# A change to a kernel

A Trainium2 kernel in Tile. Each change is traced through the code before it is run; then its result is given, and at the end why.

## The inputs

From the reference program:

~~~python
kernel_name = 'mk_prb_d1_jaxref_r8_3e673c'
~~~

The reference program's inputs, by name, type and shape:

~~~text
L0_attn_x: float32 [8, 512, 128]
L0_attn_ln_g: float32 [128]
L0_attn_ln_b: float32 [128]
L0_attn_combine_w: float32 [128, 256]
L0_attn_combine_b: float32 [128]
L0_attn_f_in_w: float32 [512, 128]
L0_attn_f_conv_w: float32 [256, 4]
L0_attn_f_conv_b: float32 [256]
L0_attn_f_x_w: float32 [40, 256]
L0_attn_f_dt_w: float32 [256, 8]
L0_attn_f_dt_b: float32 [256]
L0_attn_f_A_log: float32 [256, 16]
L0_attn_f_D: float32 [256]
L0_attn_f_out_w: float32 [128, 256]
L0_attn_b_in_w: float32 [512, 128]
L0_attn_b_conv_w: float32 [256, 4]
L0_attn_b_conv_b: float32 [256]
L0_attn_b_x_w: float32 [40, 256]
L0_attn_b_dt_w: float32 [256, 8]
L0_attn_b_dt_b: float32 [256]
L0_attn_b_A_log: float32 [256, 16]
L0_attn_b_D: float32 [256]
L0_attn_b_out_w: float32 [128, 256]
L0_ffn_router_w: float32 [8, 128]
L0_ffn_gate_w: float32 [8, 352, 128]
L0_ffn_up_w: float32 [8, 352, 128]
L0_ffn_down_w: float32 [8, 128, 352]
~~~

## The kernel

This version passes the check below. Parts that the changes do not touch are left out, as marked.

~~~python
from collections import defaultdict
from contextlib import ExitStack
from types import SimpleNamespace
import concourse.bass as bass
import concourse.tile as tile
from concourse import mybir
from concourse._compat import with_exitstack
from concourse.masks import make_identity
F32 = mybir.dt.float32
BF16 = mybir.dt.bfloat16
I32 = mybir.dt.int32
AF = mybir.ActivationFunctionType
ALU = mybir.AluOpType
AX = mybir.AxisListType
P = 128
EPS = 1e-5
DIRS = ("f", "b")
L, D, DI, R, NS, KC, E = 512, 128, 256, 8, 16, 4, 8
NH, NJ = DI // P, L // P
BY_ACT = (1, 3, 5, 7, 9, 11, 13, 15)
FIRST_BY_ACT = (3, 5, 7, 11, 13, 15)
LAST_BY_ACT, LAST_C = BY_ACT + (4, 6, 10, 12, 14), (11, 13, 15)
ROWS, ROW_C, ROW_DT = 3 * NS, 64, 96
NX = ROW_DT + R
def columns():
    at, n = {}, 0
# ... lines 27 to 38 left out
        at[k] = slice(n, n + w)
# ... lines 40 to 42 left out
def block_kernel(ctx: ExitStack, tc: tile.TileContext, a: dict, out: bass.AP):
    nc = tc.nc
    x = a["x"]
    NB = x.shape[0]
    NT = NB * NJ
    NC = a["expert_w"].shape[2] // (3 * P)
    NK = NT + E - 1
    PS = bass.MemoryType.PSUM
    def pool(name, bufs, **k):
        return ctx.enter_context(tc.tile_pool(name=name, bufs=bufs, **k))
    const, big, tmp = pool("const", 1), pool("big", 1), pool("tmp", 1)
    two, stp, rep, ffn = pool("two", 2), pool("stp", 4), pool("rep", 6), pool("ffn", 4)
    ps_y, ps_b = pool("ps_y", 1, space=PS), pool("ps_b", 4, space=PS)
    ps_mm = pool("ps_mm", 2, space=PS)
    dram = pool("dram", 1, space=bass.MemoryType.DRAM)
    def mm(shape, name):
        return ps_mm.tile(shape, F32, tag="mm", name=name)
    def term(shape, name):
        return ps_b.tile(shape, F32, tag="b", name=name)
    xt = big.tile([P, NT, D], F32, name="xt")
    at, width = columns()
    pk = const.tile([P, width], F32, name="pk")
    cuts = [0, at["f", "conv_w"].start, at["b", "in"].start, at["f", "out"].start, width]
    for b in range(NB):
        nc.sync.dma_start(
            xt[:, b * NJ : (b + 1) * NJ, :], x[b].rearrange("(j p) h -> p j h", p=P)
        )
    for lo, hi in zip(cuts, cuts[1:]):
        nc.scalar.dma_start(pk[:, lo:hi], a["pack"][:, lo:hi])
    def halves(k, n):
        return pk[:, at[k]].rearrange("p (h n) -> p h n", n=n)
    rout = pk[:, at["rout"]]
    comb = halves("comb", D)
    comb_b = pk[0:1, at["comb_b"]]
    w = {}
    for i, d in enumerate(DIRS):
        w[d, "in"] = pk[:, at[d, "in"]]
        w[d, "out"] = pk[:, at[d, "out"]]
        w[d, "dt"] = halves("dt", DI)[ROW_DT : NX + 1, i, :]
        for k, n in (("conv_w", KC), ("conv_b", 1), ("A_log", NS), ("D", 1), ("x", NX)):
            w[d, k] = halves((d, k), n)
    eps = const.tile([P, 1], F32, name="eps")
    nc.gpsimd.memset(eps, EPS)
    ident = const.tile([P, P], F32, name="ident")
    make_identity(nc, ident)
    exch = const.tile([P, P], F32, name="exch")
    nc.gpsimd.memset(exch, 0.0)
    nc.gpsimd.affine_select(
        out=exch, in_=exch, compare_op=ALU.not_equal, fill=1.0,
        base=-(P - 1), pattern=[[1, P]], channel_multiplier=1,
    )
    cdt = const.tile([P, L], F32, name="cdt")
    nc.gpsimd.memset(cdt[ROW_DT:], 1.0)
    before = const.tile([P, P], F32, name="before")
    nc.gpsimd.memset(before, 1.0)
    nc.gpsimd.affine_select(
        out=before, in_=before, compare_op=ALU.is_gt, fill=0.0,
        base=0, pattern=[[1, P]], channel_multiplier=-1,
    )
    ones = const.tile([P, P], F32, name="ones")
    nc.gpsimd.memset(ones, 1.0)
    ramp = const.tile([P, NK + 1], F32, name="ramp")
    nc.gpsimd.iota(
        ramp, pattern=[[1, NK + 1]], base=0, channel_multiplier=0,
        allow_small_or_imprecise_dtypes=True,
    )
    steps = const.tile([P, NT], F32, name="steps")
    nc.gpsimd.tensor_scalar_mul(steps, ramp[:, :NT], float(P))
    begins = const.tile([P, E], F32, name="begins")
    nc.gpsimd.memset(begins, 0.0)
    desc = const.tile([P, E], F32, name="desc")
    nc.gpsimd.iota(
        desc, pattern=[[-1, E]], base=E, channel_multiplier=0,
        allow_small_or_imprecise_dtypes=True,
    )
    sel = const.tile([ROWS, NS, P], BF16, name="sel")
    empty = const.tile([P, D + 1], F32, name="empty")
    nc.gpsimd.memset(empty, 0.0)
    nc.gpsimd.iota(
        empty[:, D:], pattern=[[0, 1]], base=NT * P, channel_multiplier=1,
        allow_small_or_imprecise_dtypes=True,
    )
    def weights(d):
        A = const.tile([P, NH, NS], F32, name=f"{d}_A")
        nc.scalar.activation(A, w[d, "A_log"], AF.Exp)
        nc.scalar.mul(A, A, -1.0)
        w[d, "A"] = A
        dd = const.tile([P, NH, P], F32, name=f"{d}_dd")
        for h in range(NH):
            nc.gpsimd.tensor_scalar_mul(dd[:, h, :], ident, w[d, "D"][:, h, :])
        w[d, "dd"] = dd
    def selector():
        nothing = const.tile([P, 1], F32, name="nothing")
        nc.vector.memset(nothing, 0.0)
        for k in range(3):
            nc.gpsimd.affine_select(
                out=sel,
                in_=sel if k else nothing[:ROWS].unsqueeze(2).to_broadcast([ROWS, NS, P]), compare_op=ALU.not_equal, fill=1.0,
                base=-k * NS, pattern=[[-1, NS], [0, P]], channel_multiplier=1,
            )
    def project_weights(d, di):
        mo = const.tile([P, NH, D], F32, name=f"{d}_mo")
        p = mm([P, NH, D], f"pm_{d}")
        for h in range(NH):
            nc.tensor.matmul(
                p[:, h, :], w[d, "out"][:, h * P : (h + 1) * P], comb[:, di, :],
                start=True, stop=True,
            )
        w[d, "mo"] = mo
        return lambda: nc.scalar.copy(mo, p)
    mv = const.tile([P, NT, 2], F32, name="mv")
    rs = const.tile([P, NT], F32, name="rs")
    rs2 = const.tile([P, NT], F32, name="rs2")
    var = const.tile([P, NT], F32, name="var")
    nw = const.tile([P, NT], F32, name="nw")
    xn = {}
    more = const.tile([P, NT], F32, name="more")
    less = const.tile([P, NT], F32, name="less")
    both = const.tile([P, NT], F32, name="both")
    off = const.tile([P, NT], F32, name="off")
    def stats(t):
        st = two.tile([P, 6], F32, tag="st", name=f"st_{t}", bufs=4)
        nc.vector.bn_stats(st, xt[:, t, :])
        nc.vector.bn_aggr(mv[:, t, :], st)
    def inverse_root(dst, src, bias):
        nc.scalar.activation(dst, src, AF.Ln, bias=bias)
        nc.scalar.activation(dst, dst, AF.Exp, scale=-0.5)
    def newton(eng, dst, src, tmp_):
        eng.tensor_mul(tmp_, dst, dst)
        eng.tensor_mul(tmp_, tmp_, src)
        eng.tensor_scalar(tmp_, tmp_, -0.5, 1.5, ALU.mult, ALU.add)
        eng.tensor_mul(dst, dst, tmp_)
    def roots(lo, hi):
        k = slice(lo, hi)
        eng = nc.gpsimd if lo else nc.vector
# ... lines 178 to 194 left out
    def first_norm(t):
        if t % 8 == 0:
            xn[t // 8] = ffn.tile([P, 8, D + 1], F32, tag="we", name=f"xn_{t}", bufs=5)
# ... lines 198 to 201 left out
        dst = xn[t // 8][:, t % 8, :D]
# ... lines 203 to 210 left out
    GROUP = 4
    M = {}
    def logits(b):
        if b == 0:
            room = ffn.tile([P, GROUP * NC * P], F32, tag="g", name="room", bufs=1)
# ... lines 216 to 225 left out
    def turned(b):
        M["xnT", b] = two.tile([P, L], F32, name=f"xnT_{b}", tag="xnT", bufs=1)
        nc.scalar.copy(M["xnT", b], M["pt", b])
    def logits_mm(b):
        p = M["pl", b] = mm([P, NJ, E], f"pl_{b}")
        for j in range(NJ):
            nc.tensor.matmul(
                p[:, j, :], M["xnT", b][:, j * P : (j + 1) * P], rout, start=True, stop=True
            )
    def logits_end(b):
        nc.scalar.copy(M["pl"][:, b * NJ : (b + 1) * NJ, :], M["pl", b])
    def arrange():
        pl = M["pl"]
        def largest(src):
            mx = mm([P, NT], "mx")
            nc.vector.tensor_reduce(mx, src, AX.X, ALU.max)
            return mx.unsqueeze(2).to_broadcast([P, NT, E])
# ... lines 243 to 267 left out
        count, tiles, ends = (small[:, i] for i in range(3))
# ... lines 269 to 283 left out
        whose = const.tile([P, NK + 1], F32, name="whose")
        nc.vector.tensor_reduce(whose, past, AX.X, ALU.add)
        M["whose"] = const.tile([P, NK + 1], I32, name="whose_i")
# ... lines 287 to 293 left out
        mx = const.tile([P, NT], F32, name="mx")
        nc.vector.tensor_reduce(mx, rank, AX.X, ALU.add)
        yield
        M["row"] = const.tile([P, NT], I32, name="row_i")
        nc.gpsimd.tensor_copy(M["row"], mx)
    sorted_in = dram.tile([NK * P, D + 1], F32, name="sorted_in")
    by_token = dram.tile([(NT + 1) * P, D], F32, name="by_token")
    def clear(k):
        n = min(GROUP, NK - k)
        nc.sync.dma_start(
            sorted_in[k * P : (k + n) * P, :].rearrange("(k p) h -> p k h", p=P),
            empty.unsqueeze(1).to_broadcast([P, n, D + 1]),
        )
    def scatter(t):
        i = nc.gpsimd.indirect_dma_start(
            sorted_in[:, :], bass.IndirectOffsetOnAxis(ap=M["row"][:, t : t + 1], axis=0),
            xn[t // 8][:, t % 8, :], None,
        )
        tc.add_to_no_dep_group("scatter", i.ins)
    T, G = {}, {}
    def expert_load(k):
        e = nc.sync.value_load(M["whose"][0:1, k : k + 1], min_val=0, max_val=E - 1)
        T[k] = ffn.tile([P, 3, NC, P], F32, tag="we", name=f"we_{k}", bufs=5)
        nc.sync.dma_start(
            T[k].rearrange("p g c i -> p (g c i)"),
            a["expert_w"][bass.ds(e, 1), :, :].rearrange("o p k -> p (o k)"),
        )
    def rows_of(ks, t):
        return t[ks[0] * P : (ks[-1] + 1) * P, :].rearrange("(k p) h -> p k h", p=P)
    def tokens_load(ks):
        t = G[ks[0], "x"] = ffn.tile(
            [P, GROUP, D + 1], F32, tag="xe", name=f"xe_{ks[0]}", bufs=1
        )
        nc.sync.dma_start(t[:, : len(ks), :], rows_of(ks, sorted_in))
    def expert_in(ks):
        p = G[ks[0], "p"] = mm([P, GROUP, P], f"pxe_{ks[0]}")
        for i in range(len(ks)):
            nc.tensor.transpose(p[:, i, :], G[ks[0], "x"][:, i, :D], ident)
    def expert_in_end(ks):
        t = ffn.tile([P, GROUP, P], F32, tag="xeT", name=f"xeT_{ks[0]}", bufs=1)
        nc.scalar.copy(t[:, : len(ks)], G[ks[0], "p"][:, : len(ks)])
        G[ks[0], "xT"] = t
        G[ks[0], "to"] = two.tile([P, GROUP], I32, tag="to", name=f"to_{ks[0]}")
        nc.gpsimd.tensor_copy(G[ks[0], "to"][:, : len(ks)], G[ks[0], "x"][:, : len(ks), D])
    def pieces(ks, b):
        return range(4 * b, min(4 * b + 4, len(ks) * NC))
    def expert_mm(ks, b, which):
        p = G[ks[0], which, b] = mm([P, 4, P], f"pg_{ks[0]}{which}{b}")
        for q in pieces(ks, b):
            i, c = divmod(q, NC)
            nc.tensor.matmul(
                p[:, q - 4 * b, :], T[ks[i]][:, which, c, :], G[ks[0], "xT"][:, i, :],
                start=True, stop=True,
            )
    def part_of_g(ks, b):
        q = pieces(ks, b)
        g = G[ks[0], "g"].rearrange("p k c i -> p (k c) i")
        return g[:, q[0] : q[-1] + 1], len(q)
    def expert_gate_end(ks, b):
        if b == 0:
            G[ks[0], "g"] = ffn.tile(
                [P, GROUP, NC, P], F32, tag="g", name=f"g_{ks[0]}", bufs=1
            )
        g, n = part_of_g(ks, b)
        nc.scalar.copy(g, G[ks[0], 0, b][:, :n])
    def expert_silu(ks):
        g = G[ks[0], "g"][:, : len(ks)]
        nc.scalar.activation(g, g, AF.Silu)
    def expert_up_end(ks, b):
        g, n = part_of_g(ks, b)
        nc.vector.tensor_mul(g, g, G[ks[0], 1, b][:, :n])
    def expert_down(ks, part):
        if part == 0:
            G[ks[0], "p"] = mm([P, GROUP, D], f"pde_{ks[0]}")
        p = G[ks[0], "p"]
        for i, k in list(enumerate(ks))[2 * part : 2 * part + 2]:
            for c in range(NC):
                nc.tensor.matmul(
                    p[:, i, :], G[ks[0], "g"][:, i, c, :], T[k][:, 2, c, :],
                    start=(c == 0), stop=(c == NC - 1),
                )
    def expert_down_end(ks):
        ye = ffn.tile([P, GROUP, D], F32, tag="ye", name=f"ye_{ks[0]}", bufs=1)
        nc.scalar.copy(ye[:, : len(ks)], G[ks[0], "p"][:, : len(ks)])
        G[ks[0], "y"] = ye
    def send(ks, i):
        d = nc.gpsimd.indirect_dma_start(
            by_token[:, :],
            bass.IndirectOffsetOnAxis(ap=G[ks[0], "to"][:, i : i + 1], axis=0),
            G[ks[0], "y"][:, i, :], None,
        )
        tc.add_to_no_dep_group("send", d.ins)
    def fetch(b):
        t = G["out", b] = ffn.tile(
            [P, NJ, D], F32, tag=("xe", "xeT", "ye")[b % 3], name=f"moe_{b}", bufs=1
        )
        nc.sync.dma_start(
            t, by_token[b * L : (b + 1) * L, :].rearrange("(j p) h -> p j h", p=P)
        )
    def fetch_end(b):
        xs = xt[:, b * NJ : (b + 1) * NJ, :]
        nc.gpsimd.tensor_add(xs, xs, G["out", b])
    units = [(b, d) for b in range(NB) for d in DIRS]
    S = {}
    C = [{} for _ in units]
    def prepare(v):
        b, d = units[v]
        eng = nc.gpsimd if v else nc.vector
        here = v in (1, 3, 4, 5)
        ends_log = v in (4, 5)
        bank = mm if v else term
        c = C[v]
        cw, cb = w[d, "conv_w"], w[d, "conv_b"]
        def norm():
            S[b] = tmp.tile([P, NJ, D], F32, tag="xm", name=f"xm_{b}")
            for j in range(NJ):
                t = b * NJ + j
                nc.scalar.activation(
                    S[b][:, j, :], xt[:, t, :], AF.Identity,
                    bias=off[:, t : t + 1], scale=both[:, t : t + 1],
                )
        def residual():
            for t in range(b * NJ, (b + 1) * NJ):
                nc.gpsimd.tensor_scalar(
                    xt[:, t, :], xt[:, t, :], more[:, t : t + 1], less[:, t : t + 1],
                    ALU.mult, ALU.add,
                )
        def turn():
            p = c["p"] = bank([P, L], f"ptm_{v}")
            for j in range(NJ):
                dst = p[:, j * P : (j + 1) * P]
                if d == "f":
                    nc.tensor.transpose(dst, S[b][:, j, :], ident)
                else:
                    nc.tensor.matmul(dst, S[b][:, NJ - 1 - j, :], exch, start=True, stop=True)
        def turn_end():
            c["xin"] = tmp.tile([P, L], F32, name=f"xin_{v}", tag="xin")
            nc.scalar.activation(
                c["xin"], c["p"], AF.Identity, bias=pk[:, at["ln_b"]], scale=pk[:, at["ln_g"]]
            )
        def inner(h):
            p = c["pi", h] = bank([P, L], f"pi_{v}{h}")
            nc.tensor.matmul(
                p, w[d, "in"][:, h * P : (h + 1) * P], c["xin"], start=True, stop=True
            )
        def inner_end(h):
            if h == 0:
                c["acc"] = tmp.tile([P, NH, L], F32, tag="q", name=f"acc_{v}")
            nc.scalar.activation(
                c["acc"][:, h, :], c["pi", h], AF.Identity,
                bias=cb[:, h, :], scale=cw[:, h, KC - 1 : KC],
            )
        def conv(hs=range(NH)):
            for k in range(1, KC):
                for h in hs:
                    nc.vector.scalar_tensor_tensor(
                        c["acc"][:, h, k:], c["pi", h][:, : L - k],
                        cw[:, h, KC - 1 - k : KC - k], c["acc"][:, h, k:], ALU.mult, ALU.add,
                    )
        def gates(k):
            p = c["pz", k] = bank([P, 2, DI], f"pz_{v}{k}")
            for j in range(2):
                t = (k * 2 + j) * P
                nc.tensor.matmul(
                    p[:, j, :], c["xin"][:, t : t + P], w[d, "in"][:, DI:],
                    start=True, stop=True,
                )
        def silu():
            c["z"] = two.tile([P, NJ, DI], F32, tag="z", name=f"z_{v}")
            c["u"] = two.tile([P, NH, L], F32, tag="u", name=f"u_{v}")
            for h in range(NH):
                nc.scalar.activation(c["u"][:, h, :], c["acc"][:, h, :], AF.Silu)
            for k in range(2):
                nc.scalar.activation(c["z"][:, 2 * k : 2 * k + 2, :], c["pz", k], AF.Silu)
        def after_silu():
            nc.scalar.preload_act_table_set("natural_log_exp_and_others")
        def proj():
            p = c["px"] = bank([P, L], f"px_{v}")
            for h in range(NH):
                nc.tensor.matmul(
                    p[:NX], w[d, "x"][:, h, :], c["u"][:, h, :],
                    start=(h == 0), stop=(h == NH - 1),
                )
        def tokens_b():
            p = c["pbt"] = bank([P, NJ, NS], f"pbt_{v}")
            for j in range(NJ):
                nc.tensor.transpose(
                    p[:, j, :], cdt[:NS, j * P : (j + 1) * P], ident[:NS, :NS]
                )
        def proj_end():
            nc.scalar.copy(cdt[:NX], c["px"][:NX])
            c["cd"] = dram.tile([NS, L], F32, tag="cd", name=f"cd_{v}", bufs=3)
            nc.sync.dma_start(c["cd"], cdt[ROW_C : ROW_C + NS])
            c["bc"] = two.tile([ROWS, L], BF16, tag="bc", name=f"bc_{v}")
            c["rest"] = tmp.tile([2 * NS, L], F32, tag="rest", name=f"rest_{v}")
            nc.scalar.copy(c["bc"], c["px"][:ROWS])
        def tokens_b_end():
            c["bt"] = two.tile([P, NJ, NS], F32, tag="bt", name=f"bt_{v}")
            nc.scalar.copy(c["bt"], c["pbt"])
        def split(k):
            m = (2 - k) * NS
            src = c["rest"] if k else cdt
            eng.tensor_sub(c["rest"][:m], src[:m], c["bc"][:m])
        def split_end(k):
            m = (2 - k) * NS
            nc.scalar.copy(c["bc"][:m], c["rest"][:m])
        def steps_of(h):
            p = c["pd", h] = bank([P, L], f"pd_{v}{h}")
            nc.tensor.matmul(
                p, w[d, "dt"][:, h * P : (h + 1) * P], cdt[ROW_DT : NX + 1],
                start=True, stop=True,
            )
        def size(h):
            if h == 0:
                c["q"] = tmp.tile([P, NH, L], F32, tag="q", name=f"q_{v}")
            nc.scalar.activation(c["q"][:, h, :], c["pd", h], AF.Abs)
        def powers(k=slice(0, NH)):
            if k.start == 0:
                c["ln"] = tmp.tile([P, NH, L], F32, tag="yt", name=f"ln_{v}")
            q = c["q"][:, k]
            nc.scalar.activation(q, q, AF.Exp, scale=-1.0)
            nc.scalar.activation(c["ln"][:, k], q, AF.Ln, bias=1.0)
        def lost(k=slice(0, NH)):
            if k.start == 0:
                c["w"] = tmp.tile([P, NH, L], F32, tag="w", name=f"w_{v}")
            if v == 0:
                nc.vector.tensor_scalar(
                    c["w"][:, k], c["q"][:, k], 1.0, 1.0, ALU.add, ALU.subtract
                )
            else:
                nc.vector.scalar_tensor_tensor(
                    c["w"], c["q"], 1.0,
                    c["one"].unsqueeze(2).to_broadcast([P, NH, L]), ALU.add, ALU.subtract,
                )
        def one():
            c["one"] = mm([P, 1], f"one_{v}")
            nc.tensor.matmul(c["one"], ones[0:1, :], ones[0:1, 0:1], start=True, stop=True)
        def log1p(k=slice(0, NH)):
            x, y = c["w"][:, k], c["ln"][:, k]
            eng.tensor_sub(x, c["q"][:, k], x)
            if not ends_log:
                eng.tensor_add(x, x, y)
        def delta(h):
            if h == 0:
                c["delta"] = two.tile([P, NH, L], F32, tag="delta", name=f"delta_{v}")
                c["du"] = two.tile([P, NH, L], F32, tag="du", name=f"du_{v}")
# ... lines 540 to 548 left out
        def times_u(h):
            if not here:
                eng.tensor_mul(c["du"][:, h, :], c["delta"][:, h, :], c["u"][:, h, :])
        def tokens_du(h):
            p = c["pdu", h] = mm([P, NJ, P], f"pdu_{v}{h}")
            for j in range(NJ):
                nc.tensor.transpose(
                    p[:, j, :], c["du"][:, h, j * P : (j + 1) * P], ident
                )
        def tokens_du_end(h):
            if h == 0:
                c["dut"] = two.tile([P, NJ, DI], F32, tag="dut", name=f"dut_{v}")
            nc.scalar.copy(c["dut"][:, :, h * P : (h + 1) * P], c["pdu", h])
        do = lambda f, *k: lambda: f(*k)
        if v == 0:
            return SimpleNamespace(**{
                k: f for k, f in locals().items() if callable(f)
            })
        first = [(-4 if v == 2 else -6, "ev2", norm), (0, "ev", residual)] if d == "f" else []
        return first + [
            (-1, "pe", turn), (0, "ev", turn_end),
            (0, "pe", do(inner, 0)), (0, "pe", do(inner, 1)),
            (1, "ev", do(inner_end, 0)), (1, "ev", do(inner_end, 1)),
            (2, "dv", conv),
            (2, "pe", do(gates, 0)), (2, "pe", do(gates, 1)),
            (3, "ev2", silu), (3, "ev2", after_silu),
            (4, "pe", proj), (5, "ev", proj_end),
            (5, "pe", tokens_b), (6, "ev", tokens_b_end),
            (6, "pe", do(steps_of, 0)), (6, "pe", do(steps_of, 1)),
            (7, "ev", do(size, 0)), (7, "ev", do(size, 1)),
            (6, "ev", do(split, 0)), (8, "ev2", do(split_end, 0)),
            (9, "ev2", do(split, 1)), (11, "ev2", do(split_end, 1)),
            (7, "ev", powers), (7, "pe0", one), (8, "dv", lost), (9, "ev", log1p),
            (10, "pe", do(steps_of, 0)), (11, "dv", do(delta, 0)),
            (11, "pe", do(steps_of, 1)), (12, "dv", do(delta, 1)),
            (12, "ev", do(times_u, 0)), (13, "ev", do(times_u, 1)),
            (12, "pe", do(tokens_du, 0)), (13, "ev", do(tokens_du_end, 0)),
            (13, "pe", do(tokens_du, 1)), (14, "ev", do(tokens_du_end, 1)),
        ]
    K = defaultdict(dict)
    NSTEP = len(units) * NS
    def part(s):
        u, n = divmod(s, NS)
        return units[u], n, C[u], K[s]
    def by_act(s):
        sets = {0: FIRST_BY_ACT, len(units) - 1: LAST_BY_ACT}
        return s % NS in sets.get(s // NS, BY_ACT)
    def c_in_psum(s):
        return s >= NSTEP - NS and s % NS in LAST_C
    def decay(s):
        if s >= NSTEP:
            return
        (b, d), n, c, k = part(s)
        k["dA"] = stp.tile([P, NH, L], F32, tag="dA", name=f"dA_{s}")
# ... lines 603 to 607 left out
        if c_in_psum(s):
            return
        k["cs"] = rep.tile([P, L], F32, tag="cs", name=f"cs_{s}")
        nc.sync.dma_start(k["cs"], c["cd"][n : n + 1, :].to_broadcast([P, L]))
    def scaled(s):
        if s >= NSTEP or not by_act(s):
            return
        _, n, c, k = part(s)
        k["dbt"] = two.tile([P, NJ, DI], F32, tag="dbt", name=f"dbt_{s}")
        for j in range(NJ):
            nc.scalar.activation(
                k["dbt"][:, j, :], c["dut"][:, j, :], AF.Copy,
                scale=c["bt"][:, j, n : n + 1],
            )
    def spread(s, h):
        if s >= NSTEP:
            return
        _, n, c, k = part(s)
        k["b", h] = ps_b.tile([P, L], F32, tag="b", name=f"b_{s}{h}")
        if by_act(s):
            for j in range(NJ):
                nc.tensor.transpose(
                    k["b", h][:, j * P : (j + 1) * P],
                    k["dbt"][:, j, h * P : (h + 1) * P], ident,
                )
        elif h == 0:
            nc.tensor.matmul(k["b", 0], sel[:, n, :], c["bc"], start=True, stop=True)
    def product(s, h):
        if s >= NSTEP or by_act(s):
            return
        _, n, c, k = part(s)
        nc.vector.tensor_mul(k["b", h], c["du"][:, h, :], k["b", 0])
    def scan(s, h):
        _, n, c, k = part(s)
        if h == 0:
            k["hs"] = stp.tile([P, NH, L], F32, tag="hs", name=f"hs_{s}", bufs=6)
        nc.vector.tensor_tensor_scan(
            k["hs"][:, h, :], k["dA"][:, h, :], k["b", h], 0.0, ALU.mult, ALU.add
        )
    def spread_c(s):
        if s >= NSTEP or not c_in_psum(s):
            return
        n, k = s % NS, K[s]
        k["cs"] = mm([P, L], f"c_{s}")
        row = slice(ROW_C, ROW_C + NS)
        nc.tensor.matmul(
            k["cs"], ident[row, ROW_C + n : ROW_C + n + 1].to_broadcast([NS, P]), cdt[row],
            start=True, stop=True,
        )
    def times_c(s):
        k = K[s]
        if c_in_psum(s):
            for h in range(NH):
                nc.vector.tensor_mul(k["hs"][:, h, :], k["hs"][:, h, :], k["cs"])
        else:
            nc.gpsimd.tensor_mul(
                k["hs"], k["hs"], k["cs"].unsqueeze(1).to_broadcast([P, NH, L])
            )
    def sum_up(s):
        if not 0 <= s < NSTEP:
            return
        (b, d), n, c, k = part(s)
        if n == 0:
            c["py"] = ps_y.tile([P, NJ, DI], F32, tag="y", name=f"py_{s}")
        def add_up(j, h, block, weight, **kw):
            nc.tensor.matmul(
                c["py"][:, j, h * P : (h + 1) * P],
                block[:, h, j * P : (j + 1) * P], weight, skip_group_check=True, **kw,
            )
        for h in range(NH):
            for j in range(NJ):
                add_up(
                    j, h, k["hs"], ident, is_transpose=True,
                    start=(n == 0 and j % (NJ // 2) == 0 and h == 0), stop=(n == NS - 1),
                )
        if 0 <= n - 5 < NJ * NH:
            j, h = divmod(n - 5, NH)
            add_up(j, h, c["u"], w[d, "dd"][:, h, :], start=False, stop=False)
        del K[s]
    def conclude(v):
        b, d = units[v]
        c = C[v]
        def gate(ks=range(0, NJ, 2)):
            if "yt" not in c:
                c["yt"] = tmp.tile([P, NJ, DI], F32, tag="yt", name=f"yt_{v}")
            for k in ks:
                nc.vector.tensor_mul(
                    c["yt"][:, k : k + 2], c["py"][:, k : k + 2], c["z"][:, k : k + 2]
                )
        def turned(dst, j, h):
            if d == "f":
                nc.tensor.transpose(dst, c["yt"][:, j, h * P : (h + 1) * P], ident)
            else:
                nc.tensor.matmul(
                    dst, c["yt"][:, NJ - 1 - j, h * P : (h + 1) * P], exch,
                    start=True, stop=True,
                )
        def block(y, h, j):
            return y[:, h, j, :] if len(y.shape) == 4 else y[:, h, j * P : (j + 1) * P]
        def back(h):
            p = c["pyb", h] = mm([P, L], f"pyb_{v}{h}")
            for j in range(NJ):
                turned(p[:, j * P : (j + 1) * P], j, h)
        def back_end(h):
            if h == 0:
                c["y"] = tmp.tile([P, NH, L], F32, tag="y", name=f"y_{v}")
            nc.scalar.copy(c["y"][:, h, :], c["pyb", h])
        def project(js=range(NJ), whole=True):
            if whole or js[0] == 0:
                c["po"] = mm([P, NJ, D], f"po_{v}_{js[0]}")
            p = c["po"]
            for j in js:
                for h in range(NH):
                    nc.tensor.matmul(
                        p[:, j, :], block(c["y"], h, j), w[d, "mo"][:, h, :],
                        start=(h == 0 and (d == "b" or j == js[0])),
                        stop=(d == "b" and h == NH - 1), skip_group_check=(d == "f"),
                    )
            if d == "f":
                nc.tensor.matmul(
                    p[:, js[0] : js[-1] + 1, :], ones[0:1, :],
                    comb_b.unsqueeze(1).to_broadcast([1, len(js), D]),
                    start=False, stop=True, skip_group_check=True,
                )
        def total(js=range(NJ)):
            xs = xt[:, b * NJ + js[0] : b * NJ + js[-1] + 1, :]
            nc.vector.tensor_add(xs, c["po"][:, js[0] : js[-1] + 1], xs)
        def by_pairs():
            y = tmp.tile([P, NJ, NH, P], F32, tag="y", name=f"y_{v}")
            c["y"] = y.rearrange("p j h t -> p h j t")
            pairs = [range(k, k + 2) for k in range(0, NJ, 2)]
            for i, js in enumerate(pairs):
                gate((NJ - 2 - js[0],) if d == "b" else (js[0],))
                p = c["pyb", i] = mm([P, 2, NH, P], f"pyb_{v}{i}")
                for j in js:
                    for h in range(NH):
                        turned(p[:, j - js[0], h, :], j, h)
                copy = nc.scalar.copy if i == 0 else nc.vector.tensor_copy
                copy(y[:, js[0] : js[-1] + 1], p)
            for js in pairs:
                project(js)
                total(js)
                nc.sync.dma_start(
                    out[b].rearrange("(j p) h -> p j h", p=P)[:, js[0] : js[-1] + 1, :],
                    xt[:, b * NJ + js[0] : b * NJ + js[-1] + 1, :],
                )
        if v == len(units) - 1:
            return [(2, "dv", by_pairs)]
        do = lambda f, *k: lambda: f(*k)
        return [
            (2, "dv", gate),
            (3, "pe2", do(back, 0)), (4, "ev", do(back_end, 0)),
            (4, "pe2", do(back, 1)), (5, "ev", do(back_end, 1)),
            (7, "pe", do(project, range(2), False)),
            (8, "pe", do(project, range(2, NJ), False)), (9, "dv", total),
        ]
    def store(b):
        nc.sync.dma_start(
            out[b].rearrange("(j p) h -> p j h", p=P), xt[:, b * NJ : (b + 1) * NJ, :]
        )
    plan = defaultdict(list)
    def add(step, kind, f):
        plan[step, kind].append(f)
    def run(step, kind):
        for f in plan.pop((step, kind), ()):
            f()
    first = prepare(0)
    for v in range(1, len(units)):
        for n, kind, f in prepare(v):
            add((v - 1) * NS + n, kind, f)
    for v in range(len(units)):
        for n, kind, f in conclude(v):
            add((v + 1) * NS + n, kind, f)
    XN = (0, 9, 11, 13, NS, NS + 4, NS + 7, NS + 9)
    for t in range(NJ, NT):
        add(XN[t // NJ], "ev2", lambda t=t: first_norm(t))
    for t in range(NJ):
        add(0, "ev2", lambda t=t: first_norm(t))
    add(1, "ev", first.residual)
    add(3, "ev2", lambda: weights("b"))
    for b in range(NB):
        m = (7, 10, 12, 14, NS + 2, NS + 8, NS + 9, NS + 11)[b]
        add(m, "pe2", lambda b=b: logits(b))
        add(m + 1, "ev2", lambda b=b: turned(b))
        m = (8, 11, 13, 15, NS + 5, NS + 9, NS + 10, NS + 12)[b]
# ... lines 793 to 805 left out
    for g, ks in enumerate(groups):
# ... lines 807 to 809 left out
        for b in range(-(-len(ks) * NC // 4)):
            m = o + (13, 14, 14)[b]
            add(m, "pe2", lambda ks=ks, b=b: expert_mm(ks, b, 0))
            add(m + 1, "ev", lambda ks=ks, b=b: expert_gate_end(ks, b))
            m = o + NS + (3, 8, 9)[b]
            add(m, "pe2" if b else "pe0", lambda ks=ks, b=b: expert_mm(ks, b, 1))
            add(m + 1, "dv", lambda ks=ks, b=b: expert_up_end(ks, b))
        add(o + 9, "ev", lambda ks=ks: tokens_load(ks))
        add(o + 12, "pe2", lambda ks=ks: expert_in(ks))
        add(o + 13, "ev", lambda ks=ks: expert_in_end(ks))
        add(o + NS + 3, "ev", lambda ks=ks: expert_silu(ks))
        for h in range(2):
            add(o + NS + 10 + h, "pe2", lambda ks=ks, h=h: expert_down(ks, h))
        add(o + NS + 12, "late", lambda ks=ks: expert_down_end(ks))
        for i in range(len(ks)):
            at_ = 2 * NS + 2 + i // 2 if g < len(groups) - 1 else NS + 13 + i
            add(o + at_, "ev2", lambda ks=ks, i=i: send(ks, i))
    o = (begin + len(groups)) * NS + NS + 1
    for b in range(NB):
        add(o + b, "ev", lambda b=b: fetch(b))
        add(o + 3 + b, "ev", lambda b=b: fetch_end(b))
        if b < NB - 1:
            add(max(o + 4 + b, (2 * b + 2) * NS + 10), "ev", lambda b=b: store(b))
    for k in range(0, NK, GROUP):
        add(3 + k // GROUP, "ev", lambda k=k: clear(k))
    for t in range(NJ):
        stats(t)
    nc.scalar.preload_act_table_set("natural_log_exp_and_others")
    for _ in roots(0, NJ):
        pass
    weights("f")
    selector()
    ends = [project_weights(d, di) for di, d in enumerate(DIRS)]
    first.norm()
    first.turn()
    first.turn_end()
    for end in ends:
        end()
    for t in range(NJ, 5 * NJ):
        stats(t)
    for h in range(NH):
        first.inner(h)
        first.inner_end(h)
        first.conv((h,))
    for h in range(NH):
        first.gates(h)
    for t in range(5 * NJ, NT):
        stats(t)
    rest_of = roots(NJ, NT)
    first.silu()
    first.after_silu()
    next(rest_of)
    first.proj()
    first.proj_end()
    first.tokens_b()
    next(rest_of)
    first.split(0)
    first.split_end(0)
    next(rest_of)
    AHEAD = 3
    for h in range(NH):
        k = slice(h, h + 1)
        first.steps_of(h)
        first.size(h)
        first.powers(k)
        if h == 0:
            first.split(1)
            first.split_end(1)
            first.tokens_b_end()
        first.lost(k)
        first.log1p(k)
        first.delta(h)
        first.times_u(h)
    for _ in rest_of:
        pass
# ... lines 885 to 889 left out
    for h in range(NH):
        first.tokens_du(h)
    decay(1)
    for h in range(NH):
        first.tokens_du_end(h)
    scaled(1)
    for h in range(NH):
# ... lines 897 to 900 left out
    for s in range(NSTEP + 3):
        run(s, "ev")
        run(s, "ev2")
        decay(s + AHEAD)
        scaled(s + 3)
        run(s, "late")
        if s < NSTEP:
            scan(s, 0)
# ... lines 909 to 925 left out
def kernel(**inputs):
# ... lines 927 to 929 left out
    pre, ff = "L0_attn_", "L0_ffn_"
    src = {"x": inputs[pre + "x"]}
    dtype = src["x"].dtype
    at, width = columns()
    pack = np.zeros((P, width), dtype)
    def put(key, v):
        pack[:, at[key]] = np.asarray(v).reshape(P, -1)
    def by_half(v):
        v = np.asarray(v)
        return v.reshape(NH, P, -1).transpose(1, 0, 2)
    put("ln_g", inputs[pre + "ln_g"])
    put("ln_b", inputs[pre + "ln_b"])
    put("rout", np.asarray(inputs[ff + "router_w"]).T)
    put("comb", np.asarray(inputs[pre + "combine_w"]).T.reshape(2, P, D).transpose(1, 0, 2))
    for i, d in enumerate(DIRS):
        v = {k: np.asarray(inputs[f"{pre}{d}_{k}"]) for k in (
            "in_w", "conv_w", "conv_b", "x_w", "dt_w", "dt_b", "A_log", "D", "out_w"
        )}
# ... lines 948 to 950 left out
        put((d, "out"), v["out_w"])
        xw = np.zeros((DI, NX), dtype)
        for k in range(3):
            xw[:, k * NS : (k + 1) * NS] = v["x_w"][R : R + NS].T
        xw[:, ROW_C : ROW_C + NS] = v["x_w"][R + NS :].T
        xw[:, ROW_DT:] = v["x_w"][:R].T
        put((d, "x"), by_half(xw))
        c = slice(at["dt"].start + i * DI, at["dt"].start + (i + 1) * DI)
        pack[ROW_DT:NX, c] = v["dt_w"].T
        pack[NX, c] = v["dt_b"]
    pack[0, at["comb_b"]] = inputs[pre + "combine_b"]
    src["pack"] = pack
    gate, up, down = (np.asarray(inputs[ff + k]) for k in ("gate_w", "up_w", "down_w"))
    n_e, I, H = gate.shape
    n = -(-I // P)
    ew = np.zeros((n_e, P, 3, n, P), gate.dtype)
    ew[:, :, 0].reshape(n_e, P, n * P)[..., :I] = gate.transpose(0, 2, 1)
    ew[:, :, 1].reshape(n_e, P, n * P)[..., :I] = up.transpose(0, 2, 1)
    for c in range(n):
        piece = down[:, :, c * P : (c + 1) * P].transpose(0, 2, 1)
        ew[:, : piece.shape[1], 2, c] = piece
    src["expert_w"] = ew.reshape(n_e, P, -1)
    nc = bacc.Bacc("TRN2", target_bir_lowering=False, num_devices=1)
    arrays, aps = {}, {}
    for name, v in src.items():
        arrays[f"in_{name}"] = v = np.ascontiguousarray(v)
        aps[name] = nc.dram_tensor(
            f"in_{name}", v.shape, mybir.dt.from_np(v.dtype), kind="ExternalInput"
        ).ap()
    out = nc.dram_tensor("out", src["x"].shape, F32, kind="ExternalOutput").ap()
    with tile.TileContext(nc, schedule_with_timeline_sim=True) as tc:
        with tc.manual_schedule():
            block_kernel(tc, aps, out)
    r = run_bass_kernel_spmd(nc, [arrays], core_ids=[0])
    return r.results[0]["out"]
~~~

## The check

Each version is built for the chip and then run in the instruction-level simulator with its race detector on. The run must end, and the outputs must be finite and agree with the reference within bounds. A version can fail by a data race, a semaphore race, a deadlock, NaN or inf, wrong values, a read of memory that it has not written, or a refusal by the build. The simulator fills memory that was never written with NaN and refuses most reads of bytes that still belong to an earlier tile. Tile gives a tile its slot at its first write; tiles of one tag take their slots in the order in which the code first writes them, while other ready work may be reordered; a deadlock over slots is found when the kernel is built.

## Change 1, to the kernel above

~~~diff
--- before.py
+++ after.py
@@ -73,7 +73,10 @@
         return pk[:, at[k]].rearrange("p (h n) -> p h n", n=n)
     rout = pk[:, at["rout"]]
     comb = halves("comb", D)
-    comb_b = pk[0:1, at["comb_b"]]
+    comb_b = pk[0:3, at["comb_b"]]
+    bias = comb_b.bitcast(BF16).rearrange("p (n two) -> p n two", two=2)[:, :, 1]
+    one_row = const.tile([3, P], BF16, name="one_row")
+    nc.gpsimd.memset(one_row, 1.0)
     w = {}
     for i, d in enumerate(DIRS):
         w[d, "in"] = pk[:, at[d, "in"]]
@@ -91,8 +94,9 @@
         out=exch, in_=exch, compare_op=ALU.not_equal, fill=1.0,
         base=-(P - 1), pattern=[[1, P]], channel_multiplier=1,
     )
-    cdt = const.tile([P, L], F32, name="cdt")
-    nc.gpsimd.memset(cdt[ROW_DT:], 1.0)
+    cdts = [const.tile([P, L], F32, name=f"cdt_{i}") for i in range(2)]
+    for t in cdts:
+        nc.gpsimd.memset(t[ROW_DT:], 1.0)
     before = const.tile([P, P], F32, name="before")
     nc.gpsimd.memset(before, 1.0)
     nc.gpsimd.affine_select(
@@ -140,6 +144,9 @@
                 in_=sel if k else nothing[:ROWS].unsqueeze(2).to_broadcast([ROWS, NS, P]), compare_op=ALU.not_equal, fill=1.0,
                 base=-k * NS, pattern=[[-1, NS], [0, P]], channel_multiplier=1,
             )
+    def bias_pieces():
+        for m in (2, 1):
+            nc.gpsimd.tensor_sub(comb_b[:m], comb_b[:m], bias[:m])
     def project_weights(d, di):
         mo = const.tile([P, NH, D], F32, name=f"{d}_mo")
         p = mm([P, NH, D], f"pm_{d}")
@@ -404,6 +411,7 @@
         bank = mm if v else term
         c = C[v]
         cw, cb = w[d, "conv_w"], w[d, "conv_b"]
+        cdt = cdts[v % 2]
         def norm():
             S[b] = tmp.tile([P, NJ, D], F32, tag="xm", name=f"xm_{b}")
             for j in range(NJ):
@@ -450,21 +458,19 @@
                         c["acc"][:, h, k:], c["pi", h][:, : L - k],
                         cw[:, h, KC - 1 - k : KC - k], c["acc"][:, h, k:], ALU.mult, ALU.add,
                     )
-        def gates(k):
-            p = c["pz", k] = bank([P, 2, DI], f"pz_{v}{k}")
-            for j in range(2):
-                t = (k * 2 + j) * P
-                nc.tensor.matmul(
-                    p[:, j, :], c["xin"][:, t : t + P], w[d, "in"][:, DI:],
-                    start=True, stop=True,
-                )
+        def gates(h):
+            p = c["pz", h] = bank([P, L], f"pz_{v}{h}")
+            nc.tensor.matmul(
+                p, w[d, "in"][:, DI + h * P : DI + (h + 1) * P], c["xin"],
+                start=True, stop=True,
+            )
         def silu():
-            c["z"] = two.tile([P, NJ, DI], F32, tag="z", name=f"z_{v}")
+            c["z"] = two.tile([P, NH, L], F32, tag="z", name=f"z_{v}", bufs=3)
             c["u"] = two.tile([P, NH, L], F32, tag="u", name=f"u_{v}")
             for h in range(NH):
                 nc.scalar.activation(c["u"][:, h, :], c["acc"][:, h, :], AF.Silu)
-            for k in range(2):
-                nc.scalar.activation(c["z"][:, 2 * k : 2 * k + 2, :], c["pz", k], AF.Silu)
+            for h in range(NH):
+                nc.scalar.activation(c["z"][:, h, :], c["pz", h], AF.Silu)
         def after_silu():
             nc.scalar.preload_act_table_set("natural_log_exp_and_others")
         def proj():
@@ -476,27 +482,20 @@
                 )
         def tokens_b():
             p = c["pbt"] = bank([P, NJ, NS], f"pbt_{v}")
+            k = slice(2 * NS, 3 * NS)
             for j in range(NJ):
-                nc.tensor.transpose(
-                    p[:, j, :], cdt[:NS, j * P : (j + 1) * P], ident[:NS, :NS]
-                )
+                nc.tensor.transpose(p[:, j, :], cdt[k, j * P : (j + 1) * P], ident[k, k])
         def proj_end():
             nc.scalar.copy(cdt[:NX], c["px"][:NX])
             c["cd"] = dram.tile([NS, L], F32, tag="cd", name=f"cd_{v}", bufs=3)
             nc.sync.dma_start(c["cd"], cdt[ROW_C : ROW_C + NS])
-            c["bc"] = two.tile([ROWS, L], BF16, tag="bc", name=f"bc_{v}")
-            c["rest"] = tmp.tile([2 * NS, L], F32, tag="rest", name=f"rest_{v}")
-            nc.scalar.copy(c["bc"], c["px"][:ROWS])
+            c["bc"] = cdt[:ROWS].bitcast(BF16).rearrange("p (l two) -> p l two", two=2)[:, :, 1]
         def tokens_b_end():
             c["bt"] = two.tile([P, NJ, NS], F32, tag="bt", name=f"bt_{v}")
             nc.scalar.copy(c["bt"], c["pbt"])
         def split(k):
             m = (2 - k) * NS
-            src = c["rest"] if k else cdt
-            eng.tensor_sub(c["rest"][:m], src[:m], c["bc"][:m])
-        def split_end(k):
-            m = (2 - k) * NS
-            nc.scalar.copy(c["bc"][:m], c["rest"][:m])
+            nc.gpsimd.tensor_sub(cdt[:m], cdt[:m], c["bc"][:m])
         def steps_of(h):
             p = c["pd", h] = bank([P, L], f"pd_{v}{h}")
             nc.tensor.matmul(
@@ -576,8 +575,7 @@
             (5, "pe", tokens_b), (6, "ev", tokens_b_end),
             (6, "pe", do(steps_of, 0)), (6, "pe", do(steps_of, 1)),
             (7, "ev", do(size, 0)), (7, "ev", do(size, 1)),
-            (6, "ev", do(split, 0)), (8, "ev2", do(split_end, 0)),
-            (9, "ev2", do(split, 1)), (11, "ev2", do(split_end, 1)),
+            (6, "ev", do(split, 0)), (9, "ev2", do(split, 1)),
             (7, "ev", powers), (7, "pe0", one), (8, "dv", lost), (9, "ev", log1p),
             (10, "pe", do(steps_of, 0)), (11, "dv", do(delta, 0)),
             (11, "pe", do(steps_of, 1)), (12, "dv", do(delta, 1)),
@@ -648,6 +646,7 @@
         if s >= NSTEP or not c_in_psum(s):
             return
         n, k = s % NS, K[s]
+        cdt = cdts[s // NS % 2]
         k["cs"] = mm([P, L], f"c_{s}")
         row = slice(ROW_C, ROW_C + NS)
         nc.tensor.matmul(
@@ -687,63 +686,58 @@
     def conclude(v):
         b, d = units[v]
         c = C[v]
-        def gate(ks=range(0, NJ, 2)):
+        def leave(copy=nc.scalar.copy, js=range(NJ)):
             if "yt" not in c:
                 c["yt"] = tmp.tile([P, NJ, DI], F32, tag="yt", name=f"yt_{v}")
-            for k in ks:
-                nc.vector.tensor_mul(
-                    c["yt"][:, k : k + 2], c["py"][:, k : k + 2], c["z"][:, k : k + 2]
-                )
+            k = slice(js[0], js[-1] + 1)
+            copy(c["yt"][:, k], c["py"][:, k])
         def turned(dst, j, h):
-            if d == "f":
-                nc.tensor.transpose(dst, c["yt"][:, j, h * P : (h + 1) * P], ident)
-            else:
-                nc.tensor.matmul(
-                    dst, c["yt"][:, NJ - 1 - j, h * P : (h + 1) * P], exch,
-                    start=True, stop=True,
-                )
-        def block(y, h, j):
-            return y[:, h, j, :] if len(y.shape) == 4 else y[:, h, j * P : (j + 1) * P]
+            nc.tensor.transpose(dst, c["yt"][:, j, h * P : (h + 1) * P], ident)
         def back(h):
             p = c["pyb", h] = mm([P, L], f"pyb_{v}{h}")
             for j in range(NJ):
                 turned(p[:, j * P : (j + 1) * P], j, h)
-        def back_end(h):
+        def gate(h):
             if h == 0:
                 c["y"] = tmp.tile([P, NH, L], F32, tag="y", name=f"y_{v}")
-            nc.scalar.copy(c["y"][:, h, :], c["pyb", h])
+            y = c["y"][:, h, :] if d == "f" else c["y"][:, h, ::-1]
+            nc.vector.tensor_mul(y, c["pyb", h], c["z"][:, h, :])
         def project(js=range(NJ), whole=True):
-            if whole or js[0] == 0:
+            new = whole or js[0] == 0
+            if new:
                 c["po"] = mm([P, NJ, D], f"po_{v}_{js[0]}")
             p = c["po"]
+            if new and d == "f":
+                nc.tensor.matmul(
+                    p, one_row, bias.unsqueeze(1).to_broadcast([3, NJ, D]),
+                    start=True, stop=False, skip_group_check=True,
+                )
             for j in js:
                 for h in range(NH):
                     nc.tensor.matmul(
-                        p[:, j, :], block(c["y"], h, j), w[d, "mo"][:, h, :],
-                        start=(h == 0 and (d == "b" or j == js[0])),
-                        stop=(d == "b" and h == NH - 1), skip_group_check=(d == "f"),
+                        p[:, j, :], c["y"][:, h, j * P : (j + 1) * P], w[d, "mo"][:, h, :],
+                        start=(d == "b" and h == 0), stop=(h == NH - 1),
+                        skip_group_check=(d == "f"),
                     )
-            if d == "f":
-                nc.tensor.matmul(
-                    p[:, js[0] : js[-1] + 1, :], ones[0:1, :],
-                    comb_b.unsqueeze(1).to_broadcast([1, len(js), D]),
-                    start=False, stop=True, skip_group_check=True,
-                )
         def total(js=range(NJ)):
             xs = xt[:, b * NJ + js[0] : b * NJ + js[-1] + 1, :]
             nc.vector.tensor_add(xs, c["po"][:, js[0] : js[-1] + 1], xs)
         def by_pairs():
-            y = tmp.tile([P, NJ, NH, P], F32, tag="y", name=f"y_{v}")
-            c["y"] = y.rearrange("p j h t -> p h j t")
+            c["y"] = tmp.tile([P, NH, L], F32, tag="y", name=f"y_{v}")
+            blocks = lambda t: t.rearrange("p h (j t) -> p j h t", t=P)
             pairs = [range(k, k + 2) for k in range(0, NJ, 2)]
-            for i, js in enumerate(pairs):
-                gate((NJ - 2 - js[0],) if d == "b" else (js[0],))
-                p = c["pyb", i] = mm([P, 2, NH, P], f"pyb_{v}{i}")
+            late = pairs[::-1]
+            for i, js in enumerate(late):
+                leave(nc.vector.tensor_copy if i else nc.scalar.copy, js)
+            for i, js in enumerate(late):
+                k = slice(js[0], js[-1] + 1)
+                p = mm([P, 2, NH, P], f"pyb_{v}{i}")
                 for j in js:
                     for h in range(NH):
                         turned(p[:, j - js[0], h, :], j, h)
-                copy = nc.scalar.copy if i == 0 else nc.vector.tensor_copy
-                copy(y[:, js[0] : js[-1] + 1], p)
+                nc.vector.tensor_mul(
+                    blocks(c["y"][:, :, ::-1])[:, k], p, blocks(c["z"])[:, k]
+                )
             for js in pairs:
                 project(js)
                 total(js)
@@ -755,9 +749,9 @@
             return [(2, "dv", by_pairs)]
         do = lambda f, *k: lambda: f(*k)
         return [
-            (2, "dv", gate),
-            (3, "pe2", do(back, 0)), (4, "ev", do(back_end, 0)),
-            (4, "pe2", do(back, 1)), (5, "ev", do(back_end, 1)),
+            (2, "late", leave),
+            (3, "pe0", do(back, 0)), (4, "dv", do(gate, 0)),
+            (4, "pe2", do(back, 1)), (5, "dv", do(gate, 1)),
             (7, "pe", do(project, range(2), False)),
             (8, "pe", do(project, range(2, NJ), False)), (9, "dv", total),
         ]
@@ -839,6 +833,7 @@
         pass
     weights("f")
     selector()
+    bias_pieces()
     ends = [project_weights(d, di) for di, d in enumerate(DIRS)]
     first.norm()
     first.turn()
@@ -864,7 +859,7 @@
     first.tokens_b()
     next(rest_of)
     first.split(0)
-    first.split_end(0)
+    first.split(1)
     next(rest_of)
     AHEAD = 3
     for h in range(NH):
@@ -873,8 +868,6 @@
         first.size(h)
         first.powers(k)
         if h == 0:
-            first.split(1)
-            first.split_end(1)
             first.tokens_b_end()
         first.lost(k)
         first.log1p(k)
@@ -958,7 +951,7 @@
         c = slice(at["dt"].start + i * DI, at["dt"].start + (i + 1) * DI)
         pack[ROW_DT:NX, c] = v["dt_w"].T
         pack[NX, c] = v["dt_b"]
-    pack[0, at["comb_b"]] = inputs[pre + "combine_b"]
+    pack[:3, at["comb_b"]] = inputs[pre + "combine_b"]
     src["pack"] = pack
     gate, up, down = (np.asarray(inputs[ff + k]) for k in ("gate_w", "up_w", "down_w"))
     n_e, I, H = gate.shape
~~~

### Trace

1. Hunks, in order.
- `comb_b` widens to `pk[0:3]`. `bias` is its bf16 upper-half view, and `one_row` is a new [3,128] bf16 const.
- `cdt` becomes `cdts[0..1]`, [128,512] fp32 each, with rows 96 up set to 1.
- `bias_pieces` makes two in-place GpSimd subtractions.
- `prepare` picks `cdts[v % 2]`.
- `gates(h)` yields [channel, L]. `z` becomes [P,NH,L], tag "z", 3 slots.
- `tokens_b` reads rows 32..47.
- `proj_end` drops `rest` and the `bc` tile, so `bc` is a view of `cdt`. `split` works in place and `split_end` goes.
- `spread_c` picks the matching `cdt`.
- `conclude`: `leave` copies `py` to `yt`; `gate` multiplies after the transpose into `y`, reversed for "b". `project` puts the bias first, and `by_pairs` is rewritten.
- Conclude steps become late 2, pe0 3, dv 4, pe2 4, dv 5.
- The prologue calls `bias_pieces` and both splits early. The host fills three bias rows.

2. Bias pieces. `pack[:3, ...]` fills rows 0..2 and the `pk` DMA loads them. With `rearrange("p (n two) -> p n two", two=2)[:, :, 1]` the high half of each word is the truncated bf16. m=2: rows 0,1 become x-hi. m=1: row 0 loses its own high half. Row 2 gives hi, row 1 mid, row 0 low. With 8 significant bits each, three pieces cover the 24 bits. Does the in-place subtraction read overwritten bytes? The output word and both inputs of an element lie at the same address, so no element touches a neighbour's bytes. Both calls use partitions 0 and 1, on GpSimd core 0, and SBUF only.

3. The same idea in `split`. `proj_end` copies `px[:104]` to `cdt`; the three B copies are rows 0..15, 16..31 and 32..47. k=0, m=32: rows 0..31 become x-hi. k=1, m=16: rows 0..15 lose mid. Rows 32..47 stay whole, so their high half is hi. `sel` sums rows n, 16+n and 32+n: lhsT [48,128] bf16, rhs [48,512] bf16 at step 2, output one bank. The result is right. Mixed fp32 and bf16 inputs convert on read.

4. `tokens_b` now needs unsplit B. Rows 0..15 would be altered, but `k = slice(32, 48)` is never written by a split. Data and `ident[k, k]` both start at partition 32, a legal row position, and that block is an identity. Output is [128,16] per j. Does this meet another row tile in one bank? All four writes come from row tile 32 into their own `pbt` bank, so no.

5. `cdts` lifetime. v=2 writes `cdts[0]` at step 16+5=21, while unit 0's `bc` matmuls cover s=0..15, issued ahead of their scans. Unit 1 uses `cdts[1]`. At v=15, `proj_end` runs at 14*16+5=229, when unit 13's matmuls (s to 223) are traced. `spread_c` uses `cdts[s // NS % 2]`: unit 15 gives 1, as does `prepare(15)`. Rows 64..79 are untouched by splits, and the rows 96..104 that `steps_of` reads were copied or memset to 1 in both tiles. The single-buffer hazard that `bc` in place would have made is closed by the second tile.

6. `z` slots. `z_v` is written at (v-1)*16+3 and last read at (v+1)*16+5, while `z_{v+2}` is written at (v+1)*16+3. Two slots would place that write before the last read in program order. `bufs=3` gives three: v=0, 1, 2 take slots 0, 1, 2, and z_3 at step 35 follows z_0's read at step 21. Closed.

7. Gating algebra. `gates`: lhsT [128,128], rhs `xin` [128,512], so z is in scan order by channel. `back` transposes `yt` into scan order too. For "b" the output `c["y"][:, h, ::-1]` restores true time. `tensor_mul` has one PSUM input and one SBUF input, which is legal; the output is SBUF at step -1. How the builder's slice takes a negative step is not visible in the printed lines.

8. `leave` at (2, "late") must follow the unit's last `sum_up` and precede the next unit's first. That call lies in left-out lines 909 to 925, so its lag is not known; no finding rests on it. The single ACT copy spans two PSUM banks, which the Trainium skill's advanced-details page allows on trn2 for one instruction. Tile orders it against TensorE writes to that tensor.

9. The "mm" slots, two of them. Step 2 writes pz_0 and pz_1, freed by `silu` at ev2 3. Step 3 pe0 writes pyb_0, then possibly an expert tile; both are freed at dv 4. Step 4 needs px (pe), then pyb_1 (pe2). Can PE block at px with DVE waiting on later PE work? `inner` 0 and 1 at step 0 hold both slots until `conv` at dv 2, and `gates` at pe 2 needs them, which is the same shape of wait: a slot freed by dv in the step of the pe write. `gate(0)` needs only the earlier `back(0)`, `leave` and z. px is freed at ev 5, pyb_1 at dv 5, pbt at ev 6, before `steps_of`. The exact order of kinds is left out, but the printed pattern gives no cycle.

10. Tags "yt" and "y". ln_{v+1} is written at v*16+7, yt_v at (v+1)*16+2 and read by `back` at +3 and +4; ln_{v+2} follows at +7. y_v is written at +4 and +5 and read at +7 and +8. Order holds.

11. `project`, "f": the bias matmul (K=3, 512 columns) starts the bank once. As the Trainium skill's PSUM page states, `first_mm` clears the bank's bits and then sets those written, so every later `start=False` product adds onto the bias. The second call has `new` False and reuses `po`. For "b", each j starts only after the previous j has finished.

12. `by_pairs`: unit 15 is "b". Pair (2,3) is copied by ACT, pair (0,1) by DVE, in separate banks. Reversed block 2..3 of y is true block 1..0, so `project(0,1)` reads written bytes; then pair (0,1) fills blocks 3 and 2. Shapes are [128,2,2,128] on all three operands, three free dims.

13. Space: z +4096, cdt +2048, `one_row` +256, `rest` -2048, `bc` -2048: net 2304 bytes. The total cannot be formed, as `columns` and `arrange` are left out.

14. Weighing. No certain fault appears. The riskiest new access is the in-place bf16 view of `cdt`, closed by `cdts[v % 2]` and by `tokens_b` moving to rows 32..47. Residual risk lies in the unseen loop order for `leave`, the negative-step slice and space. The forecast is a pass.

Verdict before the run: it passes the check (chance of passing: 77 in 100).

### Result

The version passed the check.

## Why change 1 passed

A near version deadlocked:

~~~text
DeadlockException: Deadlock detected!
Tile pt_4_1146 (needed by I-1147, InstMatmult from kernel.py::229) is waiting for a slot of tag 'mm' of pool 'ps_mm' (bufs=2); all of that tag's slots are held by pz_20_1142, pz_21_1144.
Tile z_2_1151 (needed by I-1155, InstActivation from kernel.py::471) is waiting for a slot of tag 'z' of pool 'two' (bufs=2); all of that tag's slots are held by z_0_323, z_1_524.
If the tiles on a line above must be live at the same time, raise bufs= for their tag or give some of them another tag.
  line 981, in kernel: with tile.TileContext(nc, schedule_with_timeline_sim=True) as tc:
~~~

From that version to this one (the hunks that bear on the fault; 8 others are left out):

~~~diff
--- before.py
+++ after.py
@@ -464,5 +466,5 @@
             )
         def silu():
-            c["z"] = two.tile([P, NH, L], F32, tag="z", name=f"z_{v}")
+            c["z"] = two.tile([P, NH, L], F32, tag="z", name=f"z_{v}", bufs=3)
             c["u"] = two.tile([P, NH, L], F32, tag="u", name=f"u_{v}")
             for h in range(NH):
@@ -756,5 +751,5 @@
         return [
             (2, "late", leave),
-            (3, "pe2", do(back, 0)), (4, "dv", do(gate, 0)),
+            (3, "pe0", do(back, 0)), (4, "dv", do(gate, 0)),
             (4, "pe2", do(back, 1)), (5, "dv", do(gate, 1)),
             (7, "pe", do(project, range(2), False)),
~~~

The easiest break is the life of `z`. `gate` used to read it at step (v+1)·16+2 ("dv"), before `silu` wrote z_{v+2} at (v+1)·16+3. That order protected the two slots in the passing kernel. Now `gate` runs after `back`, at +4 and +5, so z_0 is needed until step 21 while z_2 is written at 19.

The near version kept two slots, and its message shows the cycle. z_2 waits for z_0 or z_1. `pz_20` and `pz_21`, which only that `silu` frees, hold both "mm" slots. `pt_4`, from `logits` at step 18 "pe2", waits for "mm". Unit 0's `back`, first written at step 19 and so after `pt_4` in the tag's order, is what would let `gate` release z_0; this last link is read from the code, not the message.

`bufs=3` gives z_2 a third slot, so `silu` frees the pz tiles. z_3 comes at step 35, after z_0's last read at 21. The move of `back` to "pe0" also differs, but step 19 still follows `pt_4`; its separate effect is not run. The rule, that a tag's slots are given in code order and must be free, comes from the check above and the message. The build ended there, so no program reached a chip.

The trace in hindsight. Step 6 decided it: it counted z_{v+2}'s write ahead of z_v's last read, and closed that with `bufs=3`. Step 9 looked for a PE cycle but left out `logits` at step 18 "pe2", whose `pt_4` is in the real one; it found no cycle, which the result bears out. Step 2 is false in "Both calls use partitions 0 and 1": the call with m=1 uses partition 0 only; nothing hangs on it. Step 4, and step 14 after it, overstate the need for rows 32..47: the code has `tokens_b` before the first `split` in the prologue and at "pe" 5 against "ev" 6 in `prepare`, so rows 0..15 would still be whole when it reads them. The pass settles, for the build and the simulator, the negative-step slice of step 7, the lag before `leave` in step 8 and the space of step 13. Steps 8, 9 and 13 rested partly on left-out lines. The 2304-byte net recounts correctly.

To carry over. When a change moves a tile's last read later, recount that tag's slots against its next writes, and follow what the blocked writer holds in other tags, such as the PSUM tiles it would have freed.
